# A change to a kernel

A Trainium2 kernel in Tile. Each change is traced through the code before it is run; then its result is given, and at the end why.

## The inputs

From the reference program:

~~~python
kernel_name = 'mk_xattn_ffn_d1_seqx_r4_fa3e8d'
~~~

The reference program's inputs, by name, type and shape:

~~~text
x: float32 [8, 256, 512]
fside_S2_0: float32 [256]
ctx_2048: float32 [8, 256, 512]
L0_xattn_k: float32 [32, 512]
L0_ffn_gate_w: float32 [8, 512]
L0_ffn_shared_wg: float32 [704, 512]
L0_ffn_shared_wu: float32 [704, 512]
L0_ffn_shared_wd: float32 [512, 704]
L0_ffn_exp_wg: float32 [8, 352, 512]
L0_ffn_exp_wu: float32 [8, 352, 512]
L0_ffn_exp_wd: float32 [8, 512, 352]
~~~

## The kernel

This version passes the check below. Parts that the changes do not touch are left out, as marked.

~~~python
from contextlib import ExitStack
import concourse.bass as bass
import concourse.tile as tile
from concourse import mybir
from concourse.masks import make_identity
from concourse._compat import with_exitstack
F32 = mybir.dt.float32
I32 = mybir.dt.int32
AF = mybir.ActivationFunctionType
ALU = mybir.AluOpType
AX = mybir.AxisListType
PE = mybir.EngineType.PE
P = 128
B, D, L = 8, 256, 512
NH = 8
H = D // NH
NT = 16
R = D // NT
NTOK = NT * P
NLB = L // P
NCHUNK = 4
TPC = NT // NCHUNK
TC = TPC * P
NEXP = 8
FF = 352
F_TILES = [(0, 128), (128, 128), (256, 96)]
SFF = 2 * FF
NSF = 6
LAST = SFF % P
SEVEN = 3
HT = TC // 2
NGU = 2 * NLB * FF
NWD = len(F_TILES) * L
Q = 32
NQ = P // Q
HALVES = 2 * NTOK // P
CPE = NTOK // P
SQUARES = (7, 8, 9, 11, 12, 13, 14)
NPURE, NMIX, NCOND = 26, NEXP, 16
NSURE, NHALF = NPURE + NMIX, NMIX + NCOND
NBLK = NPURE + NHALF
HP = P // 2
SIN, SOUT = (0, 0, 1, 1), (0, 1, 1, 0)
BIN, BOUT = (1, 3, 0, 2), (0, 2, 1, 3)
STRAIGHT, TURNED = (6, 7, 4, 5, 3, 2, 5, 4), (2, 3)
TZ = [(d, d - 1) for d in STRAIGHT] + [(d - 1, d) for d in TURNED] + [(1, 0), (0, 1)]
NTZ = len(TZ) * HP
TZ_AT = {(0, 3): 0, (1, 3): 2, (0, 1): 4, (1, 2): 4, (0, 2): 6, (2, 3): 8}
TZ_10, TZ_01 = 10, 11
H9 = 10
EPS = 1e-5
CTXBUFS, TZBUFS = 5, 3
WARM, FILL = 5, 3
SCALE = 2.5
# ... lines 55 to 69 left out
):
    nc = tc.nc
    V, G, A, T, S = nc.vector, nc.gpsimd, nc.scalar, nc.tensor, nc.sync
    ctx.enter_context(tc.manual_schedule())
    PS = bass.MemoryType.PSUM
    def pool(name, bufs=1, stack=ctx, **kw):
        return stack.enter_context(tc.tile_pool(name=name, bufs=bufs, **kw))
# ... lines 77 to 80 left out
    rows = pool("rows", 4)
    shp = pool("shp", stack=shared_scope)
    cvp = pool("cvp", 3, stack=conv_scope, side="right")
    ps_acc = pool("ps_acc", 3, stack=ps_scope, space=PS)
    ps_tp = pool("ps_tp", 2, stack=ps_scope, space=PS)
    x1, x2, ctxT, tzs = {}, {}, {}, {}
    def load_tile(t):
        if t < NT:
            x1[t] = cvp.tile([P, L], F32, tag="x1", name=f"x1_{t}")
            S.dma_start(out=x1[t], in_=xv[t])
            ctxT[t] = cvp.tile([P, NLB + 2, B, R], F32, tag="ctx", name=f"ctxT_{t}", bufs=CTXBUFS)
            S.dma_start(out=ctxT[t], in_=cT[t])
    def load_residual(t):
        if 0 <= t < NT:
            x2[t] = shp.tile([P, L], F32, tag="x2", name=f"x2_{t}", bufs=9)
            S.dma_start(out=x2[t], in_=x[t])
    def load_toeplitz(h):
        if h < H:
            tzs[h] = cvp.tile([P, NTZ], F32, tag="tz", name=f"tz_{h}", bufs=TZBUFS)
            S.dma_start(out=tzs[h], in_=toep[h])
# ... lines 101 to 104 left out
    ones = const.tile([P, P], F32, name="ones")
    G.memset(ones, 1.0)
    A.activation(const.tile([P, 1], F32, name="table_first"), ones[:, :1], AF.Sqrt)
    filler = rows.tile([P, 2 * P], F32, tag="xg", name="filler")
    G.memset(filler, 0.0)
    ident = const.tile([P, P], F32, name="ident")
    make_identity(nc, ident)
    skip_sb = const.tile([P, D], F32, name="skip_sb")
    S.dma_start(out=skip_sb, in_=skip.partition_broadcast(P))
    gw_sb = const.tile([P, NLB, 32], F32, name="gw_sb")
    G.memset(gw_sb, 0.0)
    S.dma_start(out=gw_sb[:, :, :NEXP], in_=gwT.rearrange("(k p) e -> p k e", p=P))
    load_tile(2)
    rank = const.tile([P, NEXP], F32, name="rank")
    base = const.tile([P, NEXP], F32, name="base")
# ... lines 120 to 122 left out
    upper = const.tile([P, P], F32, name="upper")
# ... lines 124 to 133 left out
    def iota(name, n, step, mult, base=0, dtype=F32):
        t = const.tile([P, n], dtype, name=name)
        G.iota(
            t,
            pattern=[[step, n]],
            base=base,
            channel_multiplier=mult,
            allow_small_or_imprecise_dtypes=True,
        )
        return t
    tokoff = iota("tokoff", NT, P, 1, base=-NTOK)
    lane = iota("lane", 1, 0, 1)
    place = const.tile([P, NEXP], F32, name="place")
    G.tensor_copy(place, base)
    xn_d = dram.tile([NTOK + P, L], F32, name="xn_d")
    xv_d = [dram.tile([P, L], F32, name=f"xv_d{t}") for t in range(NT)]
    cv_d = {t: dram.tile([P, L], F32, name=f"cv_d{t}") for t in SQUARES}
    NCOL = NEXP * CPE
    table = dram.tile([P * NCOL, 2], F32, name="table")
    zero = rows.tile([P, L], F32, tag="xg", name="zero")
    G.memset(zero, 0.0)
    S.dma_start(out=table.rearrange("(p c) f -> p (c f)", p=P), in_=zero[:, : 2 * NCOL])
    S.dma_start(out=xn_d[NTOK:, :], in_=zero)
    S.dma_start(out=out[NTOK:, :], in_=zero)
    entries = const.tile([P, NCHUNK, TPC, 2, 2], F32, name="entries")
    masks = []
    for n in range(2):
# ... lines 161 to 163 left out
        masks.append(const.tile([P, 2 * TPC + 1, NEXP], F32, name=f"mask{n}"))
        G.memset(masks[n], 0.0)
    wshd = shp.tile([P, NSF, L], F32, name="wshd")
    wst_d = [dram.tile([P, 14 * P], F32, name=f"wst_d{ft}") for ft in range(NSF - 1)]
    raw, ups = {}, {}
    def raw_load(ft):
        tag, n = ("hT", NSF * TC) if ft % 2 == 0 else ("tb", 4 * TC)
        whole = shp.tile([P, n], F32, tag=tag, name=f"raw_{ft}")
        raw[ft] = whole[:, : 14 * P]
        S.dma_start(out=raw[ft][:, : 8 * P], in_=sgu[:, ft * 8 * P : (ft + 1) * 8 * P])
    def raw_sums(ft):
        def q(n):
            return raw[ft][:, n * 2 * P : (n + 1) * 2 * P]
        G.tensor_tensor(q(4), q(2), q(3), ALU.add)
        G.tensor_tensor(q(2), q(0), q(2), ALU.subtract)
        G.tensor_tensor(q(5), q(4), q(0), ALU.subtract)
        G.tensor_tensor(q(6), q(1), q(5), ALU.subtract)
    def raw_store(ft):
        S.dma_start(out=wst_d[ft], in_=raw.pop(ft))
    def load_up(n):
        if n >= NCHUNK * NSF:
            return
        c, ft = divmod(n, NSF)
        w = ups[n] = shp.tile([P, 14, P], F32, tag="wst", name=f"wst_{c}_{ft}", bufs=2)
        flat = w.rearrange("p n m -> p (n m)")
        if ft == NSF - 1 or c >= SEVEN:
            m = (8 if ft < NSF - 1 else 4) * P
            A.dma_start(out=flat[:, :m], in_=sgu[:, ft * 8 * P : ft * 8 * P + m])
        else:
            A.dma_start(out=flat, in_=wst_d[ft])
    def load_shared():
        S.dma_start(
            out=wshd[:, : NSF - 1], in_=sd[: (NSF - 1) * P].rearrange("(t p) d -> p t d", p=P)
        )
        for half in range(2):
            S.dma_start(
                out=wshd[half * LAST : (half + 1) * LAST, NSF - 1], in_=sd[(NSF - 1) * P :]
            )
    def stats(mv, n, src):
        st = small.tile([P, V.BN_STATS_DIM], F32, tag="st", name=f"st{n}")
        V.bn_stats(st, src)
        V.bn_aggr(mv, st)
    eps = const.tile([P, 1], F32, name="eps")
    G.memset(eps, EPS)
    def root(n, var, scale):
        r = small.tile([P, 1], F32, tag="rstd", name=f"rstd{n}", bufs=3)
        A.activation(r, var, AF.Sqrt, scale=scale, bias=eps)
        return r
    def sums_of(src, scratch, n):
        mean = small.tile([P, 1], F32, tag="mean", name=f"mean{n}")
        var = small.tile([P, 1], F32, tag="var", name=f"var{n}")
        A.activation(scratch, src, AF.Identity, accum_out=mean)
        A.mul(mean, mean, -1.0 / L)
        A.activation(scratch, src, AF.Square, bias=mean, accum_out=var)
        return mean, var
    def bias_of(n, mean, r):
        nb = small.tile([P, 1], F32, tag="nb", name=f"nb{n}", bufs=3)
        A.mul(nb, mean, r)
        return r, nb
    def rstd_of(mv, n):
        r = root(n, mv[:, 1:2], 1.0)
        V.reciprocal(r, r)
        nb = small.tile([P, 1], F32, tag="nb", name=f"nb{n}", bufs=3)
        V.scalar_tensor_tensor(nb, mv[:, 0:1], -1.0, r, ALU.mult, ALU.mult)
        return r, nb
    def normed(xn, src, rb):
        A.activation(xn, src, AF.Identity, scale=rb[0], bias=rb[1])
    def transposed(dst, src, n):
        pt = ps_tp.tile([P, NLB, P], F32, tag="tp", name=f"pt{n}")
        for k in range(NLB):
            T.transpose(pt[:, k, :], src[:, k * P : (k + 1) * P], ident)
        A.copy(dst, pt)
    vT, convT, xfT, xn1, xn2 = {}, {}, {}, {}, {}
    def make_first_vT():
        vT[0] = cvp.tile([P, NLB, B, R], F32, tag="vT", name="vT_0")
        xn = xn1.pop(0)
        pt = ps_tp.tile([P, NLB, P], F32, tag="tp", name="ptv_0")
        for mb in range(NLB):
            k = BIN.index(mb)
            T.transpose(pt[:, k, :], xn[:, k * P : (k + 1) * P], ident)
        first = BIN.index(0)
        for at in slice(first, first + 1), slice(0, first), slice(first + 1, NLB):
            A.copy(vT[0][:, at].rearrange("p k b r -> p k (b r)"), pt[:, at])
    def make_vT(t):
        vT[t] = cvp.tile([P, NLB, B, R], F32, tag="vT", name=f"vT_{t}")
        transposed(vT[t].rearrange("p k b r -> p k (b r)"), xn1.pop(t), f"v_{t}")
    xq = {}
    def quarters(key, rows_d):
        xq[key] = cvp.tile([P, NQ, P], F32, tag="xq", name=f"xq_{key[0]}{key[1]}", bufs=3)
        for q in range(NQ):
            S.dma_start(
                out=xq[key][q * Q : (q + 1) * Q],
                in_=rows_d[:, q * P : (q + 1) * P].rearrange("(c b) m -> b c m", b=Q),
            )
    def squares_T(dst, key):
        V.transpose(
            dst.rearrange("p k (c b) -> p c k b", b=Q),
            xq.pop(key).rearrange("p c (k a) -> p c k a", a=Q),
        )
    ahead = {}
    def first_sums(t):
        if t >= NT:
            return
        xn1[t] = cvp.tile([P, NQ, NLB, Q], F32, tag="xn1", name=f"xn1_{t}", bufs=2)
        ahead[t] = sums_of(x1[t], xn1[t].rearrange("p s k a -> p (s k a)"), f"1_{t}")
    def first_root(t):
        mean, var = ahead[t]
        ahead[t] = mean, root(f"1_{t}", var, 1.0 / L)
    def first_norm(t):
        mean, r = ahead.pop(t)
        V.reciprocal(r, r)
        rb = bias_of(f"1_{t}", mean, r)
        xn = xn1.pop(t)
        normed(xn, x1.pop(t).rearrange("p (k s a) -> p s k a", s=NQ, a=Q), rb)
        A.dma_start(out=xv_d[t], in_=xn.rearrange("p s k a -> p (s k a)"))
    def square_vT(t):
        vT[t] = cvp.tile([P, NLB, B, R], F32, tag="vT", name=f"vT_{t}")
        squares_T(vT[t].rearrange("p k b r -> p k (b r)"), ("v", t))
    def second_norm(t, rb):
        xn = cvp.tile([P, L], F32, tag="xn2", name=f"xn2_{t}", bufs=2)
        normed(xn, x2[t], rb)
        A.dma_start(out=xn_d[t * P : (t + 1) * P, :], in_=xn)
        if t < NT - 1:
            return
        xn2[t] = cvp.tile([P, NLB, NQ, Q], F32, tag="xn1", name="xn2_kqa", bufs=2)
        A.copy(xn2[t], xn.rearrange("p (q k a) -> p k q a", q=NQ, a=Q))
    def xfT_of(t):
        c, i = divmod(t, TPC)
        if i == 0:
            xfT[c] = shp.tile([P, NLB, TPC, P], F32, tag="xfT", name=f"xfT_{c}", bufs=2)
        return xfT[c][:, :, i, :]
    def square_xfT(t):
        squares_T(xfT_of(t), ("f", t))
    def make_xfT(t):
        transposed(xfT_of(t), xn2.pop(t).rearrange("p k q a -> p (k q a)"), f"f_{t}")
    kvs, kss, boths = {}, {}, {}
    def head_cols(h):
        t, hh = divmod(h, 2)
        return t, slice(hh * NH, (hh + 1) * NH)
    def make_kv(h):
# ... lines 304 to 306 left out
        kv = cvp.tile([P, NLB, B, NH, NH], F32, tag="kv", name=f"kv_{h}")
        for mb in range(NLB):
            at = BIN.index(mb)
            G.tensor_tensor(
                kv[:, at],
                vT[t][:, at, :, cols].unsqueeze(2).to_broadcast([P, B, NH, NH]),
                ctxT[t][:, at, :, cols].unsqueeze(3).to_broadcast([P, B, NH, NH]),
                ALU.mult,
            )
        kvs[h] = kv
        if h >= H9:
            ks = rows.tile([P, L], F32, tag="xg", name=f"ks_{h}")
            flat = kv.rearrange("p k b j i -> p k (b j i)")
            G.tensor_tensor(ks, flat[:, BIN.index(0)], flat[:, BIN.index(1)], ALU.add)
            td = cvp.tile([P, 2, P], F32, tag="td", name=f"td_{h}", bufs=2)
            tb = tzs[h][:, : 4 * P].rearrange("p (n m q) -> p n m q", n=2, m=2)
            G.tensor_tensor(td, tb[:, :, 0], tb[:, :, 1], ALU.subtract)
            kss[h] = ks, td
    def conv_products(h):
        kv, tz = kvs.pop(h).rearrange("p k b j i -> p k (b j i)"), tzs.pop(h)
        nine = h >= H9
        if nine:
            ks, td = kss.pop(h)
            same = ps_acc.tile([P, 2, L], F32, tag="acc", name=f"same_{h}")[:, 0]
        pss = {
            n: ps_acc.tile([P, 2, B, NH, NH], F32, tag="acc", name=f"cv_{h}_{n}")
# ... lines 333 to 335 left out
        banks = [pss[n // 2][:, n % 2].rearrange("p b j i -> p (b j i)") for n in places]
# ... lines 337 to 341 left out
        def product(lb, w, x, cols=whole):
            here = [n for n in range(2) if cols.start <= n * HP < cols.stop]
            first = left[lb][here[0]] == total[lb][here[0]]
            for n in here:
                left[lb][n] -= 1
            return T.matmul(
                banks[lb][cols],
                lhsT=w,
                rhs=x,
                start=first,
                stop=all(left[lb][n] == 0 for n in here),
            )
        def of(at, n=2, rows=whole):
            return tz[rows, at * HP : (at + n) * HP]
        def diagonal():
            def corner(lb, same_in, same_out):
                n = SIN[lb] if same_in else 1 - SIN[lb]
                at = TZ_01 if (n == 0) == (same_in == same_out) else TZ_10
                cols = half[SOUT[lb] if same_out else 1 - SOUT[lb]]
                return product(lb, of(at, 1, half[n]), kv[half[n], BIN.index(lb)], cols)
# ... lines 362 to 365 left out
            tc.add_manual_dep(
# ... lines 367 to 377 left out
        else:
            order = [(0, 1), (2, 3)]
            T.matmul(same, lhsT=of(TZ_AT[0, 2]), rhs=ks, start=True, stop=True)
            again, turned = [
                rows.tile([P, L], F32, tag="xg", name=f"{name}_{h}") for name in ("same", "turned")
# ... lines 383 to 387 left out
        for pair in order:
# ... lines 389 to 398 left out
    def weigh(h, n, ps):
        t, cols = head_cols(h)
        if t not in convT:
            convT[t] = cvp.tile([P, NLB, B, R], F32, tag="conv", name=f"convT_{t}", bufs=2)
# ... lines 403 to 406 left out
        prod = cvp.tile([P, 2 * B, NH, NH], F32, tag="prod", name=f"prod_{h}_{n}", bufs=1)
# ... lines 408 to 421 left out
    BY_HEAD = "p k b (h i) -> p (k b h) i"
    def skip_products(h):
        if h >= H:
            return
        t, cols = head_cols(h)
        if t not in skips:
            skips[t] = cvp.tile([P, NLB, B, R], F32, tag="skip", name=f"skip_{t}")
        G.tensor_tensor(
            skips[t].rearrange("p k b r -> p (k b) r")[:, :, cols],
            kvs[h].rearrange("p k b j i -> p (k b) (j i)")[:, :, :: NH + 1],
            skip_sb[:, h * NH : (h + 1) * NH].unsqueeze(1).to_broadcast([P, NLB * B, NH]),
            ALU.mult,
        )
    def skip_sum(t):
        if t >= NT:
            return
        n = 2 * B * 2
        sums[t] = small.tile([P, 3 * n], F32, tag="w", name=f"w_{t}")
        V.tensor_reduce(
            sums[t][:, : 2 * n], skips[t].rearrange(BY_HEAD, i=NH), AX.X, ALU.add
        )
    def skip_turn(t):
        if t >= NT:
            return
        n = 2 * B * 2
        for half in range(2):
            A.copy(
                sums[t][half * HP : (half + 1) * HP, 2 * n :],
                sums[t][(1 - half) * HP : (2 - half) * HP, :n],
            )
    def skip_spread(t):
        if t >= NT:
            return
        G.tensor_tensor(
            skips[t].rearrange(BY_HEAD, i=NH),
            ctxT[t][:, 2:].rearrange(BY_HEAD, i=NH),
            sums.pop(t)[:, 2 * B * 2 :].unsqueeze(2).to_broadcast([P, NLB * B * 2, NH]),
            ALU.mult,
        )
    def add_skip(t):
        V.tensor_tensor(convT[t], convT[t], skips.pop(t), ALU.add)
    res = {}
    def residual_T(t):
        pt = ps_tp.tile([P, NLB, P], F32, tag="tp", name=f"ptr_{t}")
        for k in range(NLB):
            T.transpose(pt[:, k, :], convT[t][:, k].rearrange("p b r -> p (b r)"), ident)
        res[t] = pt
    def residual_squares(t):
        rt = rows.tile([P, NQ, NLB, Q], F32, tag="xT", name=f"rt_{t}", bufs=3)
# ... lines 471 to 474 left out
        S.dma_start(out=cv_d[t], in_=rt.rearrange("p j k a -> p (j k a)"))
        rd = rows.tile([P, NQ, NLB, Q], F32, tag="xT", name=f"rd_{t}", bufs=3)
# ... lines 477 to 482 left out
    def add_residual(t):
        if t not in SQUARES:
            add_residual_T(t)
            return
        V.tensor_tensor(x2[t], x2[t], res.pop(t), ALU.add)
    def add_residual_T(t):
        ps = res.pop(t).rearrange("p k (i a) -> p k i a", a=Q)
        v = x2[t].rearrange("p (i k a) -> p k i a", i=NQ, a=Q)
        V.tensor_tensor(v, v, ps, ALU.add)
    lg, plT, picks = {}, {}, {}
    scatters = []
    def route_logits(c):
        pl = ps_tp.tile([P, TC], F32, tag="tp", name=f"pl_{c}")
        for k in range(NLB):
            T.matmul(
                pl[32 * k : 32 * (k + 1)],
                lhsT=gw_sb[:, k, :],
                rhs=xfT[c][:, k].rearrange("p i t -> p (i t)"),
                start=True,
                stop=True,
            )
        lg[c] = small.tile([P, TC], F32, tag="lg", name=f"lg_{c}")
        A.copy(lg[c], pl)
    def route_T(c):
        plT[c] = ps_tp.tile([P, TPC, P], F32, tag="tp", name=f"plT_{c}")
        for i in range(TPC):
            T.transpose(plT[c][:, i, :], lg[c][:, i * P : (i + 1) * P], ident)
    shape = [P, TPC, NEXP]
    def along(t):
        return t.unsqueeze(2).to_broadcast(shape)
    def route_scores(c):
        logit = small.tile(shape, F32, tag="logit", name=f"logit_{c}")
        V.tensor_reduce(
            logit,
            plT[c].rearrange("p i (k e) -> p i e k", k=NLB)[:, :, :NEXP, :],
            AX.X,
            ALU.add,
        )
        A.activation(plT[c][:, :, :NEXP], logit, AF.Sigmoid)
    def route_pick(c):
        def rt(name, s=shape, dtype=F32):
            return small.tile(s, dtype, tag=name, name=f"{name}_{c}")
        ps = plT.pop(c)
        def pt(n, m=NEXP):
            return ps[:, :, 32 * n : 32 * n + m]
# ... lines 528 to 530 left out
        for n in range(2):
            src = left if n else score
            top.append(rt(f"top{n}", [P, TPC]))
            sel.append(rt(f"sel{n}"))
            V.tensor_reduce(top[n], src, AX.X, ALU.max)
            V.tensor_tensor(key, src, along(top[n]), ALU.is_equal)
            V.tensor_tensor(key, key, rank.unsqueeze(1).to_broadcast(shape), ALU.mult)
            V.tensor_reduce(best, key, AX.X, ALU.max)
            V.tensor_tensor(sel[n], key, along(best), ALU.is_equal)
            if n == 0:
                V.scalar_tensor_tensor(left, sel[0], -2.0, score, ALU.mult, ALU.add)
        second, den = pt(3, 1)[:, :, 0], ps[:, :, 3 * 32 + 1]
        V.tensor_reduce(second, left, AX.X, ALU.max)
        V.tensor_tensor(den, top[0], second, ALU.add)
        V.tensor_scalar(den, den, 1e-20, 1.0 / SCALE, ALU.add, ALU.mult)
        V.reciprocal(den, den)
        entry = entries[:, c]
        for n in range(2):
            V.tensor_tensor(entry[:, :, n, 1], top[n], den, ALU.mult)
        mask = masks[c % 2]
        V.tensor_tensor(key, key, along(best), ALU.is_equal)
# ... lines 552 to 554 left out
    def route_ranks(c):
        _, _, mask = picks[c]
        ps = ps_tp.tile([P, TPC + 1, NEXP], F32, tag="tp", name=f"rk_{c}")
        for n in range(TPC + 1):
            T.matmul(
                ps.rearrange("p i e -> p (i e)"),
                lhsT=ones if n else upper,
                rhs=mask[:, TPC - n : 2 * TPC + 1 - n].rearrange("p i e -> p (i e)"),
                start=(n == 0),
                stop=(n == TPC),
            )
        ranks[c] = ps
    def route_places(c):
        def rt(name, s=shape, dtype=F32):
            return small.tile(s, dtype, tag=name, name=f"{name}_{c}")
        sel, entry, _ = picks.pop(c)
        ps = ranks.pop(c)
        pos = ps[:, :TPC]
        V.tensor_tensor(pos, pos, place.unsqueeze(1).to_broadcast(shape), ALU.add)
        V.tensor_tensor(place, place, ps[:, TPC], ALU.add)
        for n in range(2):
            at, to = rt("at"), rt(f"to{n}", [P, TPC], I32)
            V.tensor_tensor(at, pos, sel[n], ALU.mult)
            with nc.allow_low_precision(reason="whole numbers below 2**14"):
                V.tensor_reduce(to, at, AX.X, ALU.add)
            for i in range(TPC):
                ins = G.indirect_dma_start(
                    out=table,
                    out_offset=bass.IndirectOffsetOnAxis(ap=to[:, i : i + 1], axis=0),
                    in_=entry[:, i, n, :],
                    in_offset=None,
                    bounds_check=P * NCOL - 1,
                    oob_is_err=True,
                )
                tc.declare_no_dep(ins.ins, group="table", reason="no two rows have one place")
                tc.add_to_no_dep_group("table", ins.ins)
                scatters.append(ins)
    hTs, tbs = {}, {}
    owed, owed_last = [], []
    def token_sums(c, engine):
        tb = tbs[c] = shp.tile([P, 4, 2, HT], F32, tag="tb", name=f"tb_{c}")
        b11, b12, b21, b22 = [
            xfT[c][:, k : k + 2].rearrange("p k i t -> p k (i t)")[:, :, n : n + HT]
            for k in (0, 2)
            for n in (0, HT)
        ]
        t1, t2, t3, t4 = [tb[:, n] for n in range(4)]
        engine.tensor_tensor(t1, b12, b11, ALU.subtract)
        engine.tensor_tensor(t2, b22, t1, ALU.subtract)
        engine.tensor_tensor(t4, b21, t2, ALU.subtract)
        engine.tensor_tensor(t3, b22, b12, ALU.subtract)
    def seven_step(c, ft):
        n = c * NSF + ft
        load_up(n + 1)
        w = ups.pop(n)
        if ft == 0:
            hTs[c] = shp.tile([P, NSF, TC], F32, tag="hT", name=f"hT_{c}")
        pair = ps_acc.tile([P, 2, TC], F32, tag="acc", name=f"gu_{c}_{ft}")
        first, second = slice(0, HT), slice(HT, TC)
        p11, p12, p21, p22 = [pair[:, n, at] for n in range(2) for at in (first, second)]
        g = shp.tile([P, TC], F32, tag="g", name=f"g_{c}_{ft}", bufs=2)
        u = hTs[c][:, ft, :]
        def rhs(k, at):
            return xfT[c][:, k : k + 2].rearrange("p k i t -> p k (i t)")[:, :, at]
        tb = tbs[c]
        for n, (ps, a, b, copy) in enumerate((
            (p22, 0, rhs(0, first), g[:, first]),
            (p12, 4, tb[:, 0], u[:, second]),
            (p11, 1, rhs(2, first), None),
            (p22, 5, tb[:, 1], g[:, second]),
            (p21, 3, tb[:, 3], None),
            (p12, 6, rhs(2, second), None),
            (p22, 2, tb[:, 2], u[:, first]),
        )):
            for k in range(2):
                T.matmul(
                    ps,
                    lhsT=w[:, 2 * a + k],
                    rhs=b[:, k],
                    start=n < 2 and k == 0,
                    stop=k == 1,
                    skip_group_check=True,
                )
            if copy is not None:
                A.copy(copy, ps)
        def rest():
            V.tensor_tensor(g, g, pair[:, 0], ALU.add)
            sg = shp.tile([P, TC], F32, tag="sg", name=f"sg_{c}_{ft}", bufs=1)
            A.activation(sg, g, AF.Sigmoid)
            V.tensor_tensor(u, u, pair[:, 1], ALU.add)
            G.tensor_tensor(sg, sg, g, ALU.mult)
            owed_last.append(lambda: V.tensor_tensor(u, u, sg, ALU.mult))
        owed.append(rest)
    def up_step(c, ft):
        if c < SEVEN and ft < NSF - 1:
            seven_step(c, ft)
            return
        n = c * NSF + ft
        load_up(n + 1)
        w7 = ups.pop(n)
        if ft == 0:
            hTs[c] = shp.tile([P, NSF, TC], F32, tag="hT", name=f"hT_{c}")
        rhs = [xfT[c][:, k].rearrange("p i t -> p (i t)") for k in range(NLB)]
        pair = ps_acc.tile([P, 2, TC], F32, tag="acc", name=f"gu_{c}_{ft}")
        def product(n):
            ps = pair[:, n]
            for k in range(NLB):
                T.matmul(
                    ps, lhsT=w7[:, n * NLB + k], rhs=rhs[k], start=(k == 0), stop=(k == NLB - 1)
                )
            return ps
        if ft < NSF - 1:
            w = P
            g, u = product(0), product(1)
        else:
            w = LAST
            g = product(0)
            u = g[w:]
        sg = shp.tile([P, TC], F32, tag="g", name=f"sg_{c}_{ft}", bufs=2)
        A.activation(sg[:w], g[:w], AF.Sigmoid)
        def rest():
            V.tensor_tensor(sg[:w], sg[:w], g[:w], ALU.mult)
            if ft < NSF - 1:
                V.tensor_tensor(hTs[c][:, ft, :], sg, u, ALU.mult)
                return
            for half in range(2):
                V.tensor_tensor(
                    by_half(hTs[c][half * w : (half + 1) * w, ft], half),
                    by_half(sg[:w], half),
                    by_half(u, half),
                    ALU.mult,
                )
        owed.append(rest)
    def by_half(a, half):
        return a.rearrange("p (i h t) -> p i h t", h=2, t=P)[:, :, half]
    pair, both = [], []
    def down_step(c, i):
        settle()
        finish()
        t = c * TPC + i
        if i % 2 == 0:
            both.append(ps_acc.tile([P, 2, L], F32, tag="acc", name=f"dn_{t}"))
        ps = both[-1][:, i % 2]
        for ft in range(NSF - 1):
            T.matmul(
                ps,
                lhsT=hTs[c][:, ft, i * P : (i + 1) * P],
                rhs=wshd[:, ft, :],
                start=(ft == 0),
                stop=False,
            )
        pair.append((t, ps))
        if i % 2 == 0:
            return
        for half, (tt, pp) in enumerate(pair):
            at = slice(half * LAST, (half + 1) * LAST)
            j = tt - c * TPC
            T.matmul(
                pp,
                lhsT=hTs[c][at, NSF - 1, j * P : (j + 1) * P],
                rhs=wshd[at, NSF - 1, :],
                start=False,
                stop=True,
            )
        ready = pair[:]
        pair.clear()
        def rest():
            for tt, pp in ready:
                V.tensor_tensor(x2[tt], pp, x2[tt], ALU.add)
                S.dma_start(out=out[tt * P : (tt + 1) * P, :], in_=x2[tt])
        owed.append(rest)
    def down_steps(c, i, n):
        for j in range(i, i + n):
            down_step(c, j)
    steps = []
    for c in range(NCHUNK):
        steps += [(8 * c + 11, up_step, c, ft) for ft in range(NSF)]
        n = 2 if c < NCHUNK - 2 else 1
        steps += [(8 * c + 11, down_steps, c, i, n) for i in range(0, TPC, n)]
    def finish():
        while owed_last:
            owed_last.pop(0)()
    def settle():
        finish()
        while owed:
            owed.pop(0)()
    def g(name, s, dtype=F32):
        return const.tile(s, dtype, name=name)
    def block_experts():
        V.tensor_tensor(place, place, base, ALU.subtract)
        counts = small.tile([P, TC], F32, tag="lg", name="counts")
        full = counts[:, : NEXP * CPE].rearrange("p (e i) -> p e i", i=CPE)
        V.tensor_tensor(
# ... lines 748 to 759 left out
        gap = g("gap", [P, NEXP])
        V.tensor_scalar(gap, nblk, -1.0, float(CPE), ALU.mult, ALU.add)
        V.memset(gap[:, NEXP - 1 :], 1000.0)
        full_k = [P, NPURE, NEXP]
# ... lines 764 to 770 left out
        ek = g("ek", [P, NPURE], I32)
        with nc.allow_low_precision(reason="whole numbers below 8"):
            V.tensor_reduce(ek, past[:, :, : NEXP - 1], AX.X, ALU.add)
        V.tensor_tensor(past, past, gap.unsqueeze(1).to_broadcast(full_k), ALU.mult)
        col = g("col", [P, NPURE])
        V.tensor_reduce(col, past, AX.X, ALU.add)
        V.tensor_tensor(col, col, blockno, ALU.add)
        pick = g("pick", [P, NPURE])
        V.tensor_scalar(pick, col, lane, None, ALU.is_equal)
        return ek, pick, nblk, ends
    def half_experts(nblk, ends):
        odd = g("odd", [P, NEXP])
        V.scalar_tensor_tensor(odd, nblk, -float(P), place, ALU.mult, ALU.add)
        V.tensor_scalar(odd, odd, float(HP), None, ALU.is_gt)
        V.tensor_scalar(ends[:, :NEXP], ends[:, :NEXP], 2.0, None, ALU.mult)
        V.tensor_scalar(nblk, nblk, 2.0, None, ALU.mult)
        begin = g("begin", [P, 1])
        V.tensor_scalar_max(begin, ends[:, NEXP - 1 : NEXP], 2.0 * NPURE)
# ... lines 789 to 797 left out
        most = NEXP - 1
        V.tensor_scalar(skip_by[:, :NEXP], nblk, -1.0, float(HALVES), ALU.mult, ALU.add)
        V.tensor_tensor(skip_by[:, NEXP:-1], skip_by[:, :most], nblk[:, 1:], ALU.add)
        V.tensor_tensor(skip_by[:, NEXP:-1], skip_by[:, NEXP:-1], odd[:, :most], ALU.subtract)
# ... lines 802 to 806 left out
        past = small.tile([P, TC], F32, tag="lg", name="past_half")[:, : NHALF * 2 * NEXP]
# ... lines 808 to 813 left out
        )
        V.tensor_tensor(past, past, skip_by.unsqueeze(1).to_broadcast(segs), ALU.mult)
        half = g("half", [P, NHALF])
        V.tensor_reduce(half, past, AX.X, ALU.add)
# ... lines 818 to 825 left out
        eh = g("eh", [P, NHALF], I32)
        with nc.allow_low_precision(reason="whole numbers below 8"):
            V.tensor_reduce(eh, past[:, :, : NEXP - 1], AX.X, ALU.add)
        any_half = g("any_half", [P, 2, NHALF])
        for n in range(2):
            V.tensor_scalar(any_half[:, n], half, float(-n), lane2, ALU.add, ALU.is_equal)
        first_half = g("first_half", [P, NEXP])
        V.tensor_scalar(first_half, first_block, lane, None, ALU.is_equal)
        used = g("used", [P, 1], I32)
        V.tensor_copy(used, ends[:, 2 * NEXP - 1 :])
        return eh, any_half, first_half, used
    def load_table():
        tab = const.tile([P, P, 2], F32, name="tab")
        second, first = slice(HP, P), slice(0, HP)
        by_block = table.rearrange("(k b) f -> k b f", b=P)
        most = P - 16
        for p0, p1, to, k0, half in (
            (0, P, first, 0, second),
            (0, most, second, 1, first),
            (most, P - 1, second, most + 1, first),
            (P - 1, P, second, 0, first),
        ):
            ins = S.dma_start(out=tab[p0:p1, to], in_=by_block[k0 : k0 + p1 - p0, half])
            for s in scatters:
                tc.add_manual_dep(
                    ins.ins,
                    s.ins.name,
                    mybir.DependencyInfo(
                        mybir.DependencyClass.Sync, mybir.DependencyReason.DATA
                    ),
                    reason="the table's rows come from all of them",
                )
        return tab
# ... lines 859 to 861 left out
    def lay_rows(to, ps, name, at=slice(0, P)):
        spare = g(name, [P, to.shape[1]])
        V.tensor_scalar(spare[at], ps, 0.0, lane[at], ALU.is_equal, ALU.mult)
        V.scalar_tensor_tensor(to, ps, float(NTOK), spare[at], ALU.add, ALU.add)
    def slots(tab, pick):
        ps = ps_tp.tile([P, 2, NPURE], F32, tag="tp", name="slots_ps")
        for f in range(2):
            T.matmul(ps[:, f, :], lhsT=tab[:, :, f], rhs=pick, start=True, stop=True)
        lay_rows(row[:, :NPURE], ps[:, 0, :], "spare")
        V.tensor_copy(gate[:, :NPURE], ps[:, 1, :])
    def half_slots(any_half, first_half):
        ps = ps_tp.tile([P, 3, NHALF], F32, tag="tp", name="halves_ps")
# ... lines 874 to 883 left out
        for at, f, to in ((1, 0, 0), (1, 1, 1), (0, 0, 2)):
# ... lines 885 to 890 left out
            )
        for n, m in enumerate((NHALF, NMIX)):
            at, cols = halves[n], slice(NPURE, NPURE + m)
            lay_rows(row[at, cols], ps[at, 0, :m], f"spare_{n}", at)
            V.tensor_copy(gate[at, cols], ps[at, 1, :m])
        lay_rows(second_row, ps[halves[0], 2, :NMIX], "spare_2", halves[0])
    def first_of_all(t):
        mv = small.tile([P, V.BN_AGGR_DIM], F32, tag="mv", name=f"mvp_{t}")
        stats(mv, f"p_{t}", x1[t])
        xn1[t] = cvp.tile([P, L], F32, tag="xn1", name=f"xn1_{t}", bufs=2)
        r = root(f"p_{t}", mv[:, 1:2], 1.0)
        V.reciprocal(r, r)
        V.tensor_scalar(xn1[t], x1.pop(t), mv[:, 0:1], r, ALU.subtract, ALU.mult)
    first_of_all(0)
    warm = ps_acc.tile([P, 2, L], F32, tag="acc", name="warm")[:, 0, : 2 * P]
    def fill(n):
        for _ in range(n):
            T.matmul(warm, lhsT=ones, rhs=filler, start=True, stop=True)
# ... lines 909 to 936 left out
    def step():
        nonlocal done
        _, f, *a = next(todo)
        f(*a)
        done += 1
    for h in range(H):
        t, odd = divmod(h, 2)
        load_toeplitz(h + 2)
        if not odd:
            load_tile(t + 3)
            load_residual(t - 1)
        elif t == NT - 1:
            load_residual(t)
        if h == 9:
            load_shared()
        for f, ft in raw_plan.get(h, ()):
            if f is raw_load:
                f(ft)
        c, r = divmod(h - 10, 8)
        if c >= 0 and r == 2:
            route_scores(c)
        settle()
        if odd and t + 2 < NT:
            first_root(t + 2)
        pss = conv_products(h)
        if odd:
            skip_turn(t)
        if not odd:
            first_sums(t + 2)
        elif t + 2 < NT:
            first_norm(t + 2)
            quarters(("v", t + 2), xv_d[t + 2])
        nine, picks_here = h >= H9, c >= 0 and r == 2
        if not nine:
            weigh(h, 0, pss[0])
        if odd and t > 0:
            add_residual(t - 1)
            mv = small.tile([P, V.BN_AGGR_DIM], F32, tag="mv", name=f"mv_{h}")
# ... lines 975 to 977 left out
            nb = small.tile([P, 1], F32, tag="nb", name=f"nb2_{t}", bufs=3)
            V.tensor_scalar(nb, mv[:, 0:1], rt, -1.0, ALU.mult, ALU.mult)
            second_norm(t - 1, (rt, nb))
            quarters(("f", t - 1), xn_d[(t - 1) * P : t * P, :])
        if not odd and t > 0:
            add_skip(t - 1)
            if t - 1 in SQUARES:
                residual_squares(t - 1)
            if t + 1 < NT:
                square_vT(t + 1)
            if t > 1 and not picks_here:
                square_xfT(t - 2)
        if picks_here:
            route_pick(c)
        if c >= 0 and r == 4:
            route_places(c)
        if nine:
# ... lines 995 to 998 left out
        else:
            weigh(h, 1, pss[1])
        if not odd:
            skip_sum(t)
        if h == 0:
# ... lines 1004 to 1006 left out
        make_kv(h + 2)
        skip_products(h + 2)
        for f, ft in raw_plan.get(h, ()):
            if f is not raw_load:
                f(ft)
        if r == 0 and 0 <= c < SEVEN:
            token_sums(c, G)
        if h == 10:
            load_up(0)
        finish()
        while done < h - 10 + (h >= 29) + h // (H - 1) and steps[done][0] <= h:
            settle()
            step()
        if not odd and t > 0 and t - 1 not in SQUARES:
            residual_T(t - 1)
        if c >= 0:
            if r == 0:
                route_logits(c)
            if r == 1:
# ... lines 1026 to 1028 left out
    last_t, last_c = NT - 1, NCHUNK - 1
    settle()
    add_skip(last_t)
    square_xfT(last_t - 1)
    step()
    residual_T(last_t)
    settle()
    add_residual(last_t)
    mv = small.tile([P, V.BN_AGGR_DIM], F32, tag="mv", name="mv_last")
# ... lines 1038 to 1043 left out
    wgu_sb = wgu_pool.tile([P, NEXP, NGU], F32, name="wgu_sb")
    for e in range(NEXP):
        S.dma_start(out=wgu_sb[:, e], in_=egu[e])
    step()
    assert done == len(steps) - NSF - TPC
    route_logits(last_c)
    settle()
    step()
    route_T(last_c)
    route_scores(last_c)
    route_pick(last_c)
    settle()
    step()
    route_ranks(last_c)
# ... lines 1058 to 1060 left out
    tab = load_table()
    settle()
    for n in range(3):
        step()
        settle()
    step()
    slots(tab, pick)
    half_slots(any_half, first_half)
    settle()
    xn_q = xn_d.rearrange("t (q l) -> (t q) l", q=NQ)
    xgs, xTs, eks = {}, {}, {}
    late = []
    def send_late():
        while late:
            send, *half = late.pop()
            send(*half)
    picked_ds = {}
    def rows_in(b):
        return P if b < NSURE else HP
    def gather(b):
        n = rows_in(b)
        own = rows if b < NSURE else spare
        picked = own.tile([P, L], F32, tag="picked", name=f"picked_{b}", bufs=2 if b < NSURE else 1)
        G.indirect_dma_start(
            out=picked[:n],
            out_offset=None,
            in_=xn_d,
            in_offset=bass.IndirectOffsetOnAxis(ap=row[:n, b : b + 1], axis=0),
# ... lines 1089 to 1091 left out
        picked_d = dram.tile([n, L], F32, name=f"picked_d_{b}")
        S.dma_start(out=picked_d, in_=picked[:n])
        picked_ds[b] = picked_d
    def bring(b):
        n, picked_d = rows_in(b), picked_ds.pop(b)
        xgs[b] = (rows if b < NSURE else spare).tile([P, NQ, P], F32, tag="xg", name=f"xg_{b}")
        for q in range(NQ):
            S.dma_start(
                out=xgs[b][q * Q : (q + 1) * Q, : n // Q],
                in_=picked_d[:, q * P : (q + 1) * P].rearrange("(c b) m -> b c m", b=Q),
            )
    def load_ek(b):
        i = b - NPURE
        e = nc.values_load(
            ek[0:1, b : b + 1] if i < 0 else eh[0:1, i : i + 1], engines=[PE], min_val=0,
            max_val=NEXP - 1 if i >= 0 else min(b, NEXP - 1),
            skip_runtime_bounds_check_because="an expert is a count of at most seven",
        )
        eks[b] = [(slice(0, P if i < 0 else HP), e)]
        if 0 <= i < NMIX:
            eks[b].append((slice(HP, P), i))
    def weights(sb, b, e, at, n):
        most = NEXP if b >= NPURE else min(b + 1, NEXP)
        w = sb[:, :most].rearrange("p e f -> p (e f)")
        at = e * sb.shape[2] + at
        return w[:, at : at + n] if isinstance(e, int) else w[:, bass.ds(at, n)]
    def block_T(b):
        own = (rows, 3) if b < NSURE else (spare, 1)
        nq = rows_in(b) // Q
        xTs[b] = own[0].tile([P, NLB, NQ, Q], F32, tag="xT", name=f"xT_{b}", bufs=own[1])
        V.transpose(
            xTs[b][:, :, :nq].rearrange("p k c b -> p c k b"),
            xgs.pop(b)[:, :nq].rearrange("p c (k a) -> p c k a", a=Q),
        )
    AHEAD = 2
    FIRST = 7
# ... lines 1128 to 1136 left out
    for k in range(TPC):
        step()
        settle()
        if k <= AHEAD:
            block_T(seq[k])
# ... lines 1142 to 1144 left out
    wd_sb = wd_pool.tile([P, NEXP, NWD], F32, name="wd_sb")
    def load_wd(e):
        if e >= NEXP:
            return
        wde = wd_sb[:, e].rearrange("p (t d) -> p t d", d=L)
        S.dma_start(
            out=wde[:, 0:2, :], in_=ed[e, 0 : 2 * P].rearrange("(t p) d -> p t d", p=P)
        )
        S.dma_start(out=wde[: FF - 2 * P, 2, :], in_=ed[e, 2 * P : FF])
    for e in range(AHEAD):
        load_wd(e)
# ... lines 1156 to 1160 left out
    NF = len(F_TILES)
    hs, hTb = {}, {}
    def block_up(k, last):
        n = rows_in(k)
        ps = (ps_b if k < NSURE else ps_spare).tile([P, 2, L], F32, tag="up", name=f"up_{k}")
        for m in range(2):
            for j in range(NLB):
                for at, e in eks[k]:
                    T.matmul(
                        ps[at, m, :FF],
                        lhsT=xTs[k][:, j].rearrange("p c b -> p (c b)")[:, at],
                        rhs=weights(wgu_sb, k, e, (m * NLB + j) * FF, FF),
                        start=(j == 0),
                        stop=(j == NLB - 1),
                    )
        hk = (blk if k < NSURE else spare).tile([P, FF], F32, tag="h", name=f"h_{k}")
        A.activation(hk[:n], ps[:n, 0, :FF], AF.Sigmoid)
        V.tensor_tensor(hk[:n], hk[:n], ps[:n, 0, :FF], ALU.mult)
        xTs.pop(k)
        if not last:
            V.tensor_tensor(hk[:n], hk[:n], ps[:n, 1, :FF], ALU.mult)
            hs[k] = hk
            return
        hp = blk.tile([P, NF, NQ, Q], F32, tag="hp", name=f"hp_{k}", bufs=1)
        for q0, q1, n in ((0, NQ - 1, NF), (NQ - 1, NQ, NF - 1)):
            squares = slice(q0 * NF * Q, (q0 * NF + (q1 - q0) * n) * Q)
            V.tensor_tensor(
                hp[:, :n, q0:q1].rearrange("p t q a -> p q t a"),
                hk[:, squares].rearrange("p (q t a) -> p q t a", t=n, a=Q),
                ps[:, 1, squares].rearrange("p (q t a) -> p q t a", t=n, a=Q),
                ALU.mult,
            )
        hs[k] = hp
    def last_hT(k):
        hp = hs.pop(k).rearrange("p t q a -> p (t q a)")
        pt = ps_y.tile([P, NF, P], F32, tag="dn", name=f"hT_ps_{k}")
        hT = blk.tile([P, NF, NQ, Q], F32, tag="hT", name=f"hTb_{k}")
        for ft, (f0, fw) in enumerate(F_TILES):
            T.transpose(pt[:fw, ft], hp[:, f0 : f0 + fw], ident)
        A.copy(hT[:, : NF - 1].rearrange("p t c b -> p t (c b)"), pt[:, : NF - 1])
        V.tensor_copy(hT[:fw, NF - 1].rearrange("p c b -> p (c b)"), pt[:fw, NF - 1])
        hTb[k] = hT
    def block_hT(k):
        hk = hs.pop(k)
        hT = (blk if k < NSURE else spare).tile([P, NF, NQ, Q], F32, tag="hT", name=f"hTb_{k}")
        for c in range(rows_in(k) // Q):
            for q in range(NQ):
                n = min(NF, FF // Q - q * NF)
                V.transpose(
                    hT[q * Q : (q + 1) * Q, :n, c],
                    hk[c * Q : (c + 1) * Q, q * NF * Q : (q * NF + n) * Q].rearrange(
                        "p (t a) -> p t a", a=Q
                    ),
                )
        hTb[k] = hT
    def block_down(k):
        if k < NSURE:
            ps = ps_y.tile([P, L], F32, tag="dn", name=f"y_{k}")
        else:
            ps = ps_spare.tile([P, 2, L], F32, tag="up", name=f"y_{k}")[:, 0]
        hT = hTb.pop(k)
        for ft, (_, fw) in enumerate(F_TILES):
            for at, e in eks[k]:
                T.matmul(
# ... lines 1225 to 1230 left out
        y = (blk if k < NSURE else spare).tile([P, L], F32, tag="y", name=f"ys_{k}", bufs=4 if k < NSURE else 1)
        n = rows_in(k)
        A.activation(y[:n], ps[:n], AF.Copy, scale=gate[:n, k : k + 1])
        def send(at, index, col):
            G.indirect_dma_start(
                out=out,
                out_offset=bass.IndirectOffsetOnAxis(
                    ap=index[: at.stop - at.start, col : col + 1], axis=0
                ),
                in_=y[at],
                in_offset=None,
                bounds_check=NTOK + P - 1,
                oob_is_err=True,
                compute_op=ALU.add,
            )
        send(eks[k][0][0], row, k)
        if len(eks[k]) > 1:
            late.append((send, slice(HP, P), second_row, k - NPURE))
    more = nc.values_load(
        used[0:1, 0:1], min_val=2 * NPURE, max_val=2 * NPURE + NHALF,
        skip_runtime_bounds_check_because="the rows fill at most so many halves",
    )
    def rest_of_blocks():
        with tc.If(more > 2 * NPURE + NMIX):
            for b in range(NSURE, NBLK):
                gather(b)
                bring(b)
                load_ek(b)
                block_T(b)
                block_up(b, False)
                block_hT(b)
                block_down(b)
# ... lines 1263 to 1285 left out
def _orders():
    import numpy as np
    l = np.arange(L).reshape(NLB, 2, HP)
    ins = [l[mb, ::-1] if SIN[mb] else l[mb] for mb in BIN]
    outs = [l[lb, ::-1] if SOUT[lb] else l[lb] for lb in BOUT]
    ins, outs = [np.concatenate(o).reshape(L) for o in (ins, outs)]
    return ins, outs, outs.reshape(NLB, NQ, Q).transpose(1, 0, 2).reshape(L)
def _laid_out(a):
    import numpy as np
    def by_quarter(w):
        return w.reshape(NQ, NLB, Q, -1).transpose(1, 0, 2, 3).reshape(L, -1)
    ins, outs, rows = _orders()
    a = {n: v[..., rows] if v.shape[-1] == L and n != "L0_xattn_k" else v for n, v in a.items()}
    a["L0_ffn_shared_wd"], a["L0_ffn_exp_wd"] = (
        a["L0_ffn_shared_wd"][rows],
        a["L0_ffn_exp_wd"][:, rows],
    )
    ins, outs = np.argsort(rows)[ins], np.argsort(rows)[outs]
    lag = np.arange(HP)[None, :] - np.arange(HP)[:, None]
    padded = np.concatenate([np.zeros((H, P), np.float32), a["L0_xattn_k"]], axis=1)
    toep = np.concatenate(
# ... lines 1307 to 1339 left out
def kernel(**inputs):
# ... lines 1341 to 1346 left out
    for name, a in given.items():
        a = _np.ascontiguousarray(a)
        arrays[f"in_{name}_dram"] = a
        args.append(
            nc.dram_tensor(
# ... lines 1352 to 1354 left out
    args.append(nc.dram_tensor("out_0_dram", (NTOK + P, L), F32, kind="ExternalOutput").ap())
# ... lines 1356 to 1361 left out
~~~

## The check

Each version is built for the chip and then run in the instruction-level simulator with its race detector on. The run must end, and the outputs must be finite and agree with the reference within bounds. A version can fail by a data race, a semaphore race, a deadlock, NaN or inf, wrong values, a read of memory that it has not written, or a refusal by the build. The simulator fills memory that was never written with NaN and refuses most reads of bytes that still belong to an earlier tile. Tile gives a tile its slot at its first write; tiles of one tag take their slots in the order in which the code first writes them, while other ready work may be reordered; a deadlock over slots is found when the kernel is built.

## Change 1, to the kernel above

~~~diff
--- before.py
+++ after.py
@@ -184,7 +184,13 @@
         if n >= NCHUNK * NSF:
             return
         c, ft = divmod(n, NSF)
-        w = ups[n] = shp.tile([P, 14, P], F32, tag="wst", name=f"wst_{c}_{ft}", bufs=2)
+        if c >= SEVEN and ft in (2, 3):
+            if ft == 2:
+                both = shp.tile([P, 2, 8, P], F32, tag="tb", name=f"wst_{c}")
+                ups[n], ups[n + 1] = both[:, 0], both[:, 1]
+            w = ups[n]
+        else:
+            w = ups[n] = shp.tile([P, 14, P], F32, tag="wst", name=f"wst_{c}_{ft}", bufs=2)
         flat = w.rearrange("p n m -> p (n m)")
         if ft == NSF - 1 or c >= SEVEN:
             m = (8 if ft < NSF - 1 else 4) * P
@@ -590,7 +596,7 @@
                 tc.add_to_no_dep_group("table", ins.ins)
                 scatters.append(ins)
     hTs, tbs = {}, {}
-    owed, owed_last = [], []
+    owed = []
     def token_sums(c, engine):
         tb = tbs[c] = shp.tile([P, 4, 2, HT], F32, tag="tb", name=f"tb_{c}")
         b11, b12, b21, b22 = [
@@ -605,7 +611,6 @@
         engine.tensor_tensor(t3, b22, b12, ALU.subtract)
     def seven_step(c, ft):
         n = c * NSF + ft
-        load_up(n + 1)
         w = ups.pop(n)
         if ft == 0:
             hTs[c] = shp.tile([P, NSF, TC], F32, tag="hT", name=f"hT_{c}")
@@ -617,7 +622,8 @@
         def rhs(k, at):
             return xfT[c][:, k : k + 2].rearrange("p k i t -> p k (i t)")[:, :, at]
         tb = tbs[c]
-        for n, (ps, a, b, copy) in enumerate((
+        copied = []
+        for i, (ps, a, b, copy) in enumerate((
             (p22, 0, rhs(0, first), g[:, first]),
             (p12, 4, tb[:, 0], u[:, second]),
             (p11, 1, rhs(2, first), None),
@@ -627,30 +633,44 @@
             (p22, 2, tb[:, 2], u[:, first]),
         )):
             for k in range(2):
-                T.matmul(
+                ins = T.matmul(
                     ps,
                     lhsT=w[:, 2 * a + k],
                     rhs=b[:, k],
-                    start=n < 2 and k == 0,
+                    start=i < 2 and k == 0,
                     stop=k == 1,
                     skip_group_check=True,
                 )
+                for other, c_ins in copied:
+                    if other is not ps:
+                        tc.declare_no_dep(
+                            ins.ins, c_ins.ins, reason="the copy reads other columns of the banks"
+                        )
+            if i == 0:
+                load_up(n + 1)
+                if n == SEVEN * NSF - 1:
+                    load_up(n + 3)
+                    load_up(n + 4)
             if copy is not None:
-                A.copy(copy, ps)
+                copied.append((ps, A.copy(copy, ps)))
         def rest():
-            V.tensor_tensor(g, g, pair[:, 0], ALU.add)
-            sg = shp.tile([P, TC], F32, tag="sg", name=f"sg_{c}_{ft}", bufs=1)
-            A.activation(sg, g, AF.Sigmoid)
-            V.tensor_tensor(u, u, pair[:, 1], ALU.add)
-            G.tensor_tensor(sg, sg, g, ALU.mult)
-            owed_last.append(lambda: V.tensor_tensor(u, u, sg, ALU.mult))
+            V.tensor_tensor(pair[:, 0], pair[:, 0], g, ALU.add)
+            A.activation(g, pair[:, 0], AF.Silu)
+            V.tensor_tensor(pair[:, 1], pair[:, 1], u, ALU.add)
+            V.tensor_tensor(u, pair[:, 1], g, ALU.mult)
         owed.append(rest)
     def up_step(c, ft):
         if c < SEVEN and ft < NSF - 1:
             seven_step(c, ft)
             return
         n = c * NSF + ft
-        load_up(n + 1)
+        if c < SEVEN:
+            load_up(n + 1)
+            if n == SEVEN * NSF - 1:
+                load_up(n + 3)
+                load_up(n + 4)
+        elif ft in (1, 2):
+            load_up(n + 3)
         w7 = ups.pop(n)
         if ft == 0:
             hTs[c] = shp.tile([P, NSF, TC], F32, tag="hT", name=f"hT_{c}")
@@ -671,9 +691,10 @@
             g = product(0)
             u = g[w:]
         sg = shp.tile([P, TC], F32, tag="g", name=f"sg_{c}_{ft}", bufs=2)
-        A.activation(sg[:w], g[:w], AF.Sigmoid)
+        A.activation(sg[:w], g[:w], AF.Silu if c < SEVEN else AF.Sigmoid)
         def rest():
-            V.tensor_tensor(sg[:w], sg[:w], g[:w], ALU.mult)
+            if c >= SEVEN:
+                V.tensor_tensor(sg[:w], sg[:w], g[:w], ALU.mult)
             if ft < NSF - 1:
                 V.tensor_tensor(hTs[c][:, ft, :], sg, u, ALU.mult)
                 return
@@ -690,7 +711,8 @@
     pair, both = [], []
     def down_step(c, i):
         settle()
-        finish()
+        if c == SEVEN - 1 and i == 0:
+            load_up(SEVEN * NSF + 1)
         t = c * TPC + i
         if i % 2 == 0:
             both.append(ps_acc.tile([P, 2, L], F32, tag="acc", name=f"dn_{t}"))
@@ -731,11 +753,7 @@
         steps += [(8 * c + 11, up_step, c, ft) for ft in range(NSF)]
         n = 2 if c < NCHUNK - 2 else 1
         steps += [(8 * c + 11, down_steps, c, i, n) for i in range(0, TPC, n)]
-    def finish():
-        while owed_last:
-            owed_last.pop(0)()
     def settle():
-        finish()
         while owed:
             owed.pop(0)()
     def g(name, s, dtype=F32):
@@ -953,9 +971,9 @@
             if f is raw_load:
                 f(ft)
         c, r = divmod(h - 10, 8)
+        settle()
         if c >= 0 and r == 2:
             route_scores(c)
-        settle()
         if odd and t + 2 < NT:
             first_root(t + 2)
         pss = conv_products(h)
@@ -1013,7 +1031,6 @@
             token_sums(c, G)
         if h == 10:
             load_up(0)
-        finish()
         while done < h - 10 + (h >= 29) + h // (H - 1) and steps[done][0] <= h:
             settle()
             step()
@@ -1174,8 +1191,7 @@
                         stop=(j == NLB - 1),
                     )
         hk = (blk if k < NSURE else spare).tile([P, FF], F32, tag="h", name=f"h_{k}")
-        A.activation(hk[:n], ps[:n, 0, :FF], AF.Sigmoid)
-        V.tensor_tensor(hk[:n], hk[:n], ps[:n, 0, :FF], ALU.mult)
+        A.activation(hk[:n], ps[:n, 0, :FF], AF.Silu)
         xTs.pop(k)
         if not last:
             V.tensor_tensor(hk[:n], hk[:n], ps[:n, 1, :FF], ALU.mult)
~~~

### Trace

**1. The hunks.**
- `load_up`: for c = 3, ft 2 and 3 share one tile `both` [P,2,8,P] of tag "tb". The others stay in "wst" (bufs=2).
- `owed_last` and `finish` are removed, with their calls.
- `seven_step`: `load_up(n + 1)` moves behind product 0. `declare_no_dep` is added between matmuls into `pair` (ps_acc, "acc") and earlier `A.copy` reads of `pair`.
- `rest` now adds into PSUM in place and uses Silu. The `sg` tile and the GpSimd product go.
- `up_step`: new prefetch order, and Silu for c < 3.
- `down_step`: `load_up(19)` at c = 2, i = 0.
- Main loop: `settle()` moves ahead of `route_scores`.
- `block_up`: Silu replaces Sigmoid and the multiply.

**2. Are all weights of chunk 3 loaded?** SEVEN·NSF = 18.
- `up_step(2,5)` has n = 17 and c < 3, so it calls `load_up(18)`, `load_up(20)` and `load_up(21)`.
- `down_step(2,0)` calls `load_up(19)`.
- `up_step(3,1)` has n = 19 and loads 22. `up_step(3,2)` has n = 20 and loads 23.
- In `seven_step`, ft ≤ 4 gives n ≤ 16, so its `n == 17` branch never fires.
- Each of 18..23 is loaded once, before its `ups.pop`.
- `both[:, 0]` is [P,8,P], `flat` has 1024 columns and m = 8·128 = 1024. `w7[:, n*NLB + k]` reaches index 7, which is inside the view.

**3. Slots.** The "wst" order is 16, 17, 18, 19, 22, 23 over two slots.
- Tile 18 needs 16 released, and 16 is read only by `seven_step(2,4)`, written earlier.
- Tile 19 needs 17, read in `up_step(2,5)`, which precedes `down_step(2,0)`.
- Tile 22 needs 18, read in step (3,0). Tile 23 needs 19, read in step (3,1).
- "tb" has one slot. `both` holds 2·8·128 = 2048 floats, equal to 4·TC = 2048, so the tag does not grow. It needs `tb_2` released, whose last readers are the matmuls of `seven_step(2,4)`.
- `token_sums` runs only for c < 3, so nothing takes "tb" after `both`.
- Every slot wait points back in program order, and no cycle forms.

**4. Banks of `pair`.** The tile is [P, 2, TC] fp32 with TC = 512, so `pair[:, 0]` is one 2 KiB bank X and `pair[:, 1]` the next bank Y. HT = 256. `p11` is X columns 0:256, `p12` is X 256:512, `p21` is Y 0:256 and `p22` is Y 256:512. All four span 128 partitions, so all four quadrants.

**5. The seven products, first trip (c = 0, ft = 0).** The test `other is not ps` compares views, not banks.
- i = 0: writes p22 (Y). Copy 0 reads Y on ScalarE.
- i = 1: writes p12 (X), declared free of copy 0 (Y). The banks differ, so this is harmless. Copy 1 reads p12 (X).
- i = 2: writes p11 (X), declared free of copy 0 and of copy 1. Copy 1 reads bank X.
- i = 3: writes p22 and keeps its wait on copy 0. Copy 3 reads Y.
- i = 4: writes p21 (Y), declared free of copies 0, 1 and 3. Copy 3 reads bank Y.
- i = 5: writes p12 and keeps its wait on copy 1.
- i = 6: writes p22 and keeps its waits on copies 0 and 3.

**6. Does anything else order copy 1 against the i = 2 matmuls?**
- Copy 1 waits for the i = 1 matmuls. The i = 2 matmuls follow those on TensorE.
- Their operands are `w[:, 2]`, `w[:, 3]` and `rhs(2, first)` from `xfT`. None of these is produced by copy 1.
- The first TensorE wait on copy 1 comes at i = 5, too late for i = 2. At i = 2 the only copies written are 0 and 1, and both are declared away.
- So the TensorE write to X 0:256 and the ScalarE read of X 256:512 both become ready when i = 1 completes, with no semaphore between them.
- The same holds for copy 3 (Y 256:512) against the i = 4 matmuls (Y 0:256), since TensorE first waits on copy 3 at i = 6.

**7. Do disjoint columns make that safe?** The stated reason is "the copy reads other columns of the banks". The Trainium skill, page "PSUM — Partial Sum Buffer", states that two engines on one bank and quadrant collide even at disjoint columns. It adds that the hardware does not arbitrate and that guarding must go by bank and quadrant, not by address. Tile serialises same-bank pairs of two engines within a tensor, and the new declaration removes that edge. The kernel's other use of `declare_no_dep` concerns DRAM rows of `table`, where no bank rule applies. How the builder treats the declaration for a bank edge is not printed. As written, it names exactly these instruction pairs as unordered, which leaves a PSUM bank conflict in all 15 calls of `seven_step` (c = 0..2, ft = 0..4).

**8. Written-bits.** `start` holds at i = 0 (clears Y) and i = 1 (clears X). p11 and p21 then overwrite and the later products accumulate, as before. The in-place VectorE writes to `pair` come after the last matmul. The next user of the slot opens with `start`, for example `start=(ft == 0)` in `down_step`, so the stale sums are overwritten.

**9. Values in `rest`.**
- The old result was (u + Y)·sigmoid(g + X)·(g + X).
- The new code forms X += g, g = Silu(X), Y += u, u = Y·g, which is the same product.
- Each VectorE instruction has one PSUM input and writes fp32.
- ScalarE reads X after the VectorE add through an ordinary dependency, while VectorE works on Y, the other bank.
- `g` and `u` are fully written by copies 0 and 3, and by copies 1 and 6.

**10. Removal of `finish`.** The last multiply now sits inside `rest`, and `down_step` calls `settle()` before reading `hTs`. No call of `finish` remains in the printed lines. The removed GpSimd product takes only the waits on `sg` with it.

**11. Silu elsewhere.** The Trainium skill, page "ScalarE: Activation LUTs", lists Silu among the functions and says the compiler places table loads where needed. In `up_step` the multiply is skipped exactly when c < 3, where Silu already holds it. In `block_up`, Silu(gate) replaces sigmoid·gate on the same rows `[:n]`. Moving `settle()` before `route_scores` only reorders work on separate tiles. SBUF use falls by the "sg" tag.

**12. Left out.** `conv_products`, `weigh`, `raw_plan` and the lines between the late steps are partly unprinted, and the finding does not rest on them.

**13. Weighing.** Loads, slots, shapes and arithmetic close in steps 2, 3 and 8 to 11, so the build should go through. The fault that remains is the pair of steps 6 and 7: the i = 2 matmul into `p11` and the ScalarE copy out of `p12` share bank X with no order between them. It is missing on every schedule and is met at `seven_step(0,0)`, followed by `p21` against the copy of `p22` in bank Y. The forecast is a data race, a PSUM bank conflict, at the first shared-expert step.

Verdict before the run: it fails with a data race (chance of passing: 17 in 100).

### Result

The version failed with a data race.

~~~text
PsumBankConflict: PSUM bank conflict (core 0): Activation READ(gu_0_0_1078) and the earlier PE WRITE(gu_0_0_1078) both use PSUM bank 4, partitions 0-31, and nothing orders them: the earlier instruction is PE instruction #260 and engine Activation is only synchronized with PE instructions through #258.
Prior Instruction I-1089 :  PE Matmult out=[dt.float32@gu_0_0_1078_set:[[1024, 128], [1, 256]]] in=[dt.float32@xfT_0_532_set+1536:[[2048, 128], [1, 256]], dt.float32@wst_0_0_984_set+384:[[1792, 128], [1, 128]]] start_tensor_calc=False stop_tensor_calc=True tile_size=(128, 128) tile_position=(0, 0) 
Current Instruction I-1087 : ACT TensorCopy wait:S[PE_49]>=258 out=[dt.float32@hT_0_1077_set+256:[[3072, 128], [1, 256]]] in=[dt.float32@gu_0_0_1078_set+256:[[1024, 128], [1, 256]]]  update:S[Activation_49]++1
~~~

## Trying a fix

Steps 5 to 7 found this fault. I-1089 is the i = 2, k = 1 matmul into `p11` (weights +384, PE #260); I-1087 is copy 1 out of `p12` (+256), waiting only for #258, the last i = 1 matmul. Bank 4 is step 4's X. Copy 3 and `p21` repeat the slip in Y.

~~~diff
--- before.py
+++ after.py
@@ -634,4 +634,5 @@
         )):
             for k in range(2):
+                bank = int(ps is p21 or ps is p22)
                 ins = T.matmul(
                     ps,
@@ -643,7 +644,7 @@
                 )
                 for other, c_ins in copied:
-                    if other is not ps:
+                    if other != bank:
                         tc.declare_no_dep(
-                            ins.ins, c_ins.ins, reason="the copy reads other columns of the banks"
+                            ins.ins, c_ins.ins, reason="the copy reads the other bank"
                         )
             if i == 0:
@@ -653,5 +654,5 @@
                     load_up(n + 4)
             if copy is not None:
-                copied.append((ps, A.copy(copy, ps)))
+                copied.append((bank, A.copy(copy, ps)))
         def rest():
             V.tensor_tensor(pair[:, 0], pair[:, 0], g, ALU.add)
~~~

Only pairs in different banks stay declared. The `p11` matmuls wait again for copy 1, and the `p21` matmuls for copies 0 and 3. Each copy needs only earlier matmuls, so no wait closes a cycle, and no tile grows. The run stopped at the first shared step, so the data in the new weight slots, the in-place sums in `pair` and the Silu values are untested. Their trace closes, which favours a pass. Chance of passing: 83 in 100.

The patched version passed the check.

The run bears out the cause: with same-bank pairs ordered again, the conflict is gone, for `p21` in the second bank as well. The patch cures the fault and gives up the overlap that was illegal, a copy beside a matmul into its own bank; cross-bank declarations and the rest of the change stay. The new weight slots and the Silu hunks passed along with it, not tested alone. The try's "Each copy needs only earlier matmuls" is too narrow: a copy that first writes a tile of `g` or `hT` also waits for the earlier uses of that slot. The build found no deadlock, so its conclusion holds. The patched version was not run on a chip.

## Why change 1 failed

The rule is in the Trainium skill, page "PSUM — Partial Sum Buffer": two engines on one bank and quadrant collide even at disjoint columns. Before the change, Tile's same-bank dependency protected these matmuls and copies, and nothing declared it away.

A run on a chip would be harmed when the two overlap (not run): that page reports `PSUM_COLLISION`, status 1004, and mostly wrong data for the colliding reader.

The trace in hindsight. Steps 5 to 7 decided it, and the run settles the doubt of step 7: the declaration does remove the bank edge.

Step 10 is false in "takes only the waits on `sg`": the removed `G.tensor_tensor(sg, sg, g, ALU.mult)` also read `g`. This did not affect the outcome.

The second fault, `p21` against the copy of `p22`, was not reached in the failing run. The patched version does not have it, since both views give `bank` the value 1 and the wait stays.

Step 8 on the slot's next user rested partly on the left-out lines of `conv_products`.

To carry over. When a change adds `declare_no_dep` between two engines' accesses to a PSUM tile, map each view to its 2 KiB bank and quadrants, and check that every freed pair either shares no quadrant of a bank or is still ordered by another wait. Disjoint columns of one bank and quadrant are not independent.
